# A change to a kernel

A Trainium2 kernel in raw Bass. Each change is traced through the code before it is run; then its result is given, and at the end why.

## The inputs

From the reference program:

~~~python
kernel_name = 'mk_gnn_resnorm_d4_gnn_r8_47b7a5'
~~~

The reference program's inputs, by name, type and shape:

~~~text
x: float32 [12500, 64]
src: int32 [412500]
dst: int32 [412500]
edge_attr_32: float32 [412500, 32]
edge_type_64: int32 [412500]
edge_weight1: float32 [412500, 1]
L0_gnn_basis: float32 [64, 64, 64]
L0_gnn_comp: float32 [64, 64]
L0_gnn_bias: float32 [64]
L0_gnn_res_w: float32 [64, 64]
L0_gnn_res_b: float32 [64]
L0_gnn_gamma: float32 [64]
L0_gnn_beta: float32 [64]
L1_gnn_W1: float32 [64, 128]
L1_gnn_b1: float32 [128]
L1_gnn_W2: float32 [128, 64]
L1_gnn_b2: float32 [64]
L2_gnn_mW1: float32 [160, 128]
L2_gnn_mb1: float32 [128]
L2_gnn_mW2: float32 [128, 64]
L2_gnn_mb2: float32 [64]
L2_gnn_uW1: float32 [128, 128]
L2_gnn_ub1: float32 [128]
L2_gnn_uW2: float32 [128, 64]
L2_gnn_ub2: float32 [64]
~~~

## The kernel

This version passes the check below. Parts that the changes do not touch are left out, as marked.

~~~python
import numpy as np
import concourse.bass as bass
from concourse import mybir
from contextlib import ExitStack
F32 = mybir.dt.float32
I32 = mybir.dt.int32
BF16 = mybir.dt.bfloat16
ALU = mybir.AluOpType
ACT = mybir.ActivationFunctionType
AX = mybir.AxisListType
N = 12500
E = 412500
P = 128
NT = 98
NP = NT * P
LAST = N - (NT - 1) * P
K = 26
EB = K * P
NB = 124
NR = 64
NQ = 7
ACCW = NP + P
NPAD = NB * EB - E
FAR = 1 << 20
GRP = [(g * 4, min(4, NT - g * 4)) for g in range((NT + 3) // 4)]
EPS = 1e-5
def build(nc, x, xT, meta, dstp, wgt, efT, base, ident, iota, basis, compT, l0v, res_wT,
          W1, l1b1, W2, l1b2, mW1, mb1, mW2, mb2, uW1, ub1, uW2, ub2, out):
    ctx = ExitStack()
    with ctx:
# ... lines 31 to 43 left out
        basei = sb("basei", [P, NB + 1], I32)
        basef = sb("basef", [P, NB + 1])
        X = sb("X", [P, NT * 64])
        Z = sb("Z", [P, NT * 65])
        deg = sb("deg", [P, NT])
        flagi = sb("flagi", [1, 1], I32)
        pcol = sb("pcol", [P, 1])
        dinv = sb("dinv", [P, NT])
        st1 = sb("st1", [P, NT])
        st2 = sb("st2", [P, NT])
        acc = sb("acc", [P, ACCW])
# ... lines 55 to 58 left out
        big = sb("big", [P, 4 * K * P])
        G = [big[:, j * K * P:(j + 1) * K * P] for j in range(2)]
        OH = [big[:, (j + 2) * K * P:(j + 3) * K * P] for j in range(2)]
        mt = [sb(f"mt{j}", [P, 3 * K], I32) for j in range(2)]
        wg = [sb(f"wg{j}", [P, K]) for j in range(2)]
        ix = [sb(f"ix{j}", [P, K], I32) for j in range(2)]
        rel = [sb(f"rel{j}", [P, K]) for j in range(2)]
# ... lines 66 to 69 left out
        B3 = [big[:, NT * 64 * q:NT * 64 * (q + 1)].rearrange("p (t f) -> p t f", f=64) for q in range(2)]
        def bc_f(v, t=NT, f=64):
            return v.unsqueeze(2).to_broadcast([P, t, f])
        def bc_t(v, t, f):
            return v.unsqueeze(1).to_broadcast([P, t, f])
# ... lines 75 to 79 left out
        def edge_phase(body):
            names = ["sa", "sb", "st", "sv", "su", "sn", "sz", "sl", "sq", "sr", "sx", "sw", "sk",
                     "m0", "m1", "acc", "ix", "pool", "rel", "oh", "mul", "pe",
# ... lines 83 to 95 left out
        def chain(eng, sem):
            n = [0]
            def link(ins):
                n[0] += 1
                ins.then_inc(sem, 1)
                eng.wait_ge(sem, n[0])
            return link
        def vec(i, n=64):
            return vb[:, i * 128:i * 128 + n]
        V_BIAS, V_RESB, V_GAM, V_BET, V_B1, V_B2, V_MB1, V_MB2, V_UB2 = range(9)
        def setup(sm, block, s):
            bas = big[0:64, 0:8192].rearrange("b (i o) -> b o i", o=64)
            cT = OH[1][0:64, 0:64]
            @block.sync
            def _(e):
                for h in range(2):
                    e.dma_start(big[0:64, 4096 * h:4096 * (h + 1)], basis).then_inc(sm["w"], 16)
                loads = [(pcol[:, :], iota[0:1, :].rearrange("a b -> b a")), (X[:, :], x), (idt[:, :], ident),
                         (io[:, :], iota), (basei[:, :], base.to_broadcast([P, NB + 1]))]
                for d, sr in loads:
                    e.dma_start(d, sr).then_inc(sm["l"], 16)
                e.wait_ge(sm["l"], 16 * len(loads))
                e.sem_inc(sm["go"], 1)
            @block.scalar
            def _(e):
                e.dma_start(cT, compT).then_inc(sm["w"], 16)
                loads = [(vec(i), l0v[i:i + 1, :].to_broadcast([P, 64])) for i in range(4)]
                loads += [(vec(V_B1, 128), l1b1.to_broadcast([P, 128])), (vec(V_B2), l1b2.to_broadcast([P, 64])),
                          (vec(V_MB1, 128), mb1.to_broadcast([P, 128])), (vec(V_MB2), mb2.to_broadcast([P, 64])),
                          (vec(V_UB2), ub2.to_broadcast([P, 64]))]
                for d, sr in loads:
                    e.dma_start(d, sr).then_inc(sm["v"], 16)
                e.wait_ge(sm["v"], 16 * len(loads))
            @block.tensor
            def _(e):
                e.wait_ge(sm["w"], 48)
                for o in range(64):
                    nc.tensor.matmul(PS[o // 8][:, (o % 8) * 64:(o % 8) * 64 + 64],
                                     bas[:, o, :], cT, start=True, stop=True)
            @block.vector
            def _(e):
                nc.vector.memset(ones[:, :], 1.0)
                e.wait_ge(sm["go"], 1)
                nc.vector.tensor_copy(basef[:, :], basei[:, :])
        phase(["w", "l", "go", "v"], setup)
        def ytab(sm, block, s):
            def loc(name, shape, dt=F32):
                return s.enter_context(nc.sbuf_tensor(name, shape, dt))
            xt = [loc(f"xt{q}", [P, 4 * P]) for q in range(2)]
            xr = loc("xr", [P, 4 * P])
            xh = loc("xh", [P, 4 * P], BF16)
            xA = [loc(f"xA{q}", [P, 4 * P], BF16) for q in range(2)]
            xB = [loc(f"xB{q}", [P, 4 * P], BF16) for q in range(2)]
            R = [loc(f"R{q}", [P, 4096], BF16) for q in range(3)]
            st = [OH[0], G[0], OH[1], G[1]]
            Wt = [big[:, c * 512:(c + 1) * 512].rearrange("p (r o) -> p r o", o=8) for c in range(8)]
            R3 = [R[q][:, :].rearrange("p (r o) -> p r o", o=64) for q in range(3)]
            da = acc[:, 0:NB * K]
            di = acc[:, NB * K:2 * NB * K].bitcast(I32)
            cnt = st1[:, 0:1]
            H = 2048
            LO, HI = slice(0, 64), slice(64, P)
            def wps(c):
                return PS[c][:, :].rearrange("p (o r) -> p r o", r=64)
            def store(e, t):
                for h in range(2):
                    u = 2 * t + h
                    e.wait_ge(sm["cv"], 2 * (u + 1))
                    e.wait_ge(sm["ca"], 2 * (u + 1))
                    e.dma_start(Yd[t * P:(t + 1) * P, h * H:(h + 1) * H], st[u % 4][:, 0:H]).then_inc(sm[f"y{u % 4}"], 16)
            @block.sync
            def _(e):
                def load(g):
                    t0, n = GRP[g]
                    if g >= 2:
                        e.wait_ge(sm["sp"], 7 * (g - 1))
                    for h in (LO, HI):
                        e.dma_start(xt[g % 2][h, 0:n * P], xT[:, t0 * P:(t0 + n) * P]).then_inc(sm[f"x{g % 2}"], 16)
                load(0)
                load(1)
                e.dma_start(di, dstp).then_inc(sm["d"], 16)
                for t in range(NT):
                    if t % 4 == 2 and t // 4 + 2 < len(GRP):
                        load(t // 4 + 2)
                    store(e, t)
                for u in range(4):
                    e.wait_ge(sm[f"y{u}"], 16 * len(range(u, 2 * NT, 4)))
            @block.gpsimd
            def _(e):
                link = chain(e, sm["sp"])
                for g, (t0, n) in enumerate(GRP):
                    a = slice(0, n * P)
                    e.wait_ge(sm[f"x{g % 2}"], 32 * (g // 2 + 1))
                    if g >= 2:
                        e.wait_ge(sm["m"], 8 * (GRP[g - 2][0] + 4))
                    v = xt[g % 2]
                    link(nc.gpsimd.tensor_copy(xA[g % 2][LO, a], v[LO, a]))
                    link(nc.gpsimd.tensor_copy(xB[g % 2][LO, a], v[LO, a]))
                    link(nc.gpsimd.tensor_copy(xh[HI, a], v[HI, a]))
                    link(nc.gpsimd.tensor_tensor(xr[HI, a], v[HI, a], xh[HI, a], ALU.subtract))
                    link(nc.gpsimd.tensor_copy(xA[g % 2][HI, a], xr[HI, a]))
                    link(nc.gpsimd.tensor_tensor(xr[HI, a], xr[HI, a], xA[g % 2][HI, a], ALU.subtract))
                    link(nc.gpsimd.tensor_copy(xB[g % 2][HI, a], xr[HI, a]))
                e.wait_ge(sm["d"], 16)
                d3 = di.rearrange("p (b k) -> p b k", k=K)
                a3 = da.rearrange("p (b k) -> p b k", k=K)
                link(nc.gpsimd.tensor_copy(a3, d3))
                link(nc.gpsimd.tensor_tensor(a3, a3, basef[:, 0:NB].unsqueeze(2).to_broadcast([P, NB, K]), ALU.subtract))
                link(nc.gpsimd.tensor_scalar(da, da, 63.5, None, ALU.subtract))
# ... lines 205 to 210 stand in the diff
                for t in range(NT):
                    e.wait_ge(sm["sp"], 7 * (t // 4 + 1))
                    q, a = (t // 4) % 2, slice((t % 4) * P, (t % 4 + 1) * P)
                    for c in range(8):
                        if t:
                            e.wait_ge(sm["cv" if c % 2 == 0 else "ca"], 4 * (t - 1) + c // 2 + 1)
                        o = slice(c * 512, (c + 1) * 512)
                        nc.tensor.matmul(PS[c][:, :], xA[q][:, a], R[0][:, o], start=True, stop=False)
                        nc.tensor.matmul(PS[c][:, :], xA[q][:, a], R[1][:, o], start=False, stop=False)
# ... lines 220 to 229 stand in the diff
                            e.wait_ge(sm[f"y{u % 4}"], 16 * (u // 4))
                        e.wait_ge(sm["m"], 8 * t + c + 1)
                        copy(st[u % 4][:, (c % 4) * 512:(c % 4) * 512 + 512], PS[c][:, :]).then_inc(sm[sem], 1)
            @block.vector
            def _(e):
                for c in range(9):
                    if c < 8:
                        e.wait_ge(sm["w0"], c + 1)
                        nc.vector.tensor_tensor(Wt[c], wps(c), R3[0][:, :, 8 * c:8 * c + 8],
                                                ALU.subtract).then_inc(sm["w1"], 1)
                    if c:
                        o = slice(8 * c - 8, 8 * c)
                        e.wait_ge(sm["w2"], c)
# ... lines 243 to 255 stand in the diff
                    if c < 8:
                        nc.scalar.activation(R3[0][:, :, 8 * c:8 * c + 8], wps(c), ACT.Copy).then_inc(sm["w0"], 1)
                    if 1 <= c < 9:
                        e.wait_ge(sm["w1"], c)
                        nc.scalar.activation(R3[1][:, :, 8 * c - 8:8 * c], Wt[c - 1], ACT.Copy).then_inc(sm["w2"], 1)
# ... lines 261 to 267 stand in the diff
            def body(sm, block, s):
                gv = [G[j][:, 0:K * F].rearrange("p (k f) -> p k f", f=F) for j in range(2)]
                oh = [OH[j][:, :].rearrange("p (k n) -> p k n", n=P) for j in range(2)]
                def sync(e):
                    def load(b, j):
                        e.dma_start(mt[j][:, :], meta[b]).then_inc(sm[f"m{j}"], 16)
                        if typed:
                            e.dma_start(wg[j][:, :], wgt[b]).then_inc(sm[f"m{j}"], 16)
                    load(0, 0)
                    with e.Fori(0, NB // 2, 1) as i:
                        for j in range(2):
                            e.wait_ge(sm["acc"], 2 * i + j + 2)
                            load(2 * i + j + 1, 1 - j)
                    for j in range(2):
                        e.wait_ge(sm[f"m{j}"], (32 if typed else 16) * (NB // 2 + 1 - j))
                def gpsimd(e):
                    with e.Fori(0, NB // 2, 1) as i:
                        for j in range(2):
                            e.wait_ge(sm["acc"], 2 * i + j + 1)
                            if typed:
                                e.wait_ge(sm["ix"], 2 * i + j + 1)
                            else:
                                e.wait_ge(sm[f"m{j}"], 16 * i + 16)
                            e.sem_inc(sm["pool"], 1)
                            idx = ix[j] if typed else mt[j]
                            for k in range(K):
                                e.indirect_dma_start(
                                    gv[j][:, k, 0:64], None, table,
                                    bass.IndirectOffsetOnAxis(ap=idx[:, k:k + 1], axis=0)).then_inc(sm[f"g{j}"], 16)
                def vector(e):
                    e.sem_inc(sm["acc"], 2)
                    def prep(b, j, n):
                        e.wait_ge(sm[f"m{j}"], (32 if typed else 16) * n)
                        if typed:
                            nc.vector.scalar_tensor_tensor(out=ix[j][:, :], in0=mt[j][:, 0:K], scalar=float(NR),
                                                           in1=mt[j][:, 2 * K:3 * K], op0=ALU.mult,
                                                           op1=ALU.add).then_inc(sm["ix"], 1)
                        nc.vector.tensor_scalar(rel[j][:, :], mt[j][:, K:2 * K], basef[:, bass.ds(b, 1)], None,
                                                ALU.subtract).then_inc(sm["rel"], 1)
                        e.wait_ge(sm["rel"], b + 1)
                        nc.vector.tensor_tensor(oh[j], bc_t(io[:, :], K, P), bc_f(rel[j][:, :], K, P),
                                                ALU.is_equal).then_inc(sm["oh"], 1)
                    if typed:
                        for j in range(2):
                            nc.vector.memset(gv[j][:, :, 64:65], 1.0)
                    prep(0, 0, 1)
                    with e.Fori(0, NB // 2, 1) as i:
                        for j in range(2):
                            b = 2 * i + j
                            prep(b + 1, 1 - j, i + 1 + j)
                            if typed:
                                e.wait_ge(sm[f"g{j}"], 16 * K * i + 16 * K)
                                nc.vector.tensor_tensor(gv[j][:, :, 0:64], gv[j][:, :, 0:64],
                                                        bc_f(wg[j][:, :], K, 64), ALU.mult).then_inc(sm["mul"], 1)
                            at = e.value_load(basei[0:1, bass.ds(b, 1)], min_val=0, max_val=N - 1)
                            e.wait_ge(sm["pe"], b + 1)
                            e.wait_ge(sm["acc"], b + 2)
                            dst = acc[0:F, bass.ds(at, P)]
                            nc.vector.tensor_tensor(dst, dst, PS[j][0:F, 0:P], ALU.add).then_inc(sm["acc"], 1)
                def tensor(e):
                    with e.Fori(0, NB // 2, 1) as i:
                        for j in range(2):
                            e.wait_ge(sm["oh"], 2 * i + j + 1)
                            if typed:
                                e.wait_ge(sm["mul"], 2 * i + j + 1)
                            else:
                                e.wait_ge(sm[f"g{j}"], 16 * K * i + 16 * K)
                            e.wait_ge(sm["acc"], 2 * i + j + 1)
                            for k in range(K):
                                last = nc.tensor.matmul(PS[j][0:F, 0:P], gv[j][:, k, :], oh[j][:, k, :],
                                                        start=(k == 0), stop=(k == K - 1))
                            last.then_inc(sm["pe"], 1)
                choose(sm, block, {"sync": sync, "gpsimd": gpsimd, "vector": vector, "tensor": tensor},
                       general(sm, table, typed, False))
            edge_phase(body)
        def choose(sm, block, fast, slow):
            engines = {"sync": block.sync, "gpsimd": block.gpsimd, "vector": block.vector,
                       "tensor": block.tensor, "scalar": block.scalar}
            for name in engines:
                def run(e, name=name):
                    v = e.value_load(flagi[0:1, 0:1], min_val=0, max_val=NB * EB)
# ... lines 349 to 355 left out
        def general(sm, table, typed, wide):
# ... lines 357 to 365 left out
            def chunks(e, f):
                with e.Fori(0, NB, 1) as b:
                    with e.Fori(0, K, 1) as k:
                        f(b, k, b * K + k)
            def tiles(e, f):
                with e.Fori(0, NT, 1) as t:
                    f(t)
            def sync(e):
# ... lines 374 to 378 left out
                else:
                    e.sem_inc(sm["sw"], 16)
                def f(b, k, c):
                    e.wait_ge(sm["sk"], c + 1)
                    e.dma_start(mI, meta[b].rearrange("p (s k) -> p s k", k=K)[:, :, bass.ds(k, 1)],
# ... lines 384 to 387 left out
                e.wait_ge(sm["sk"], NB * K + 1)
# ... lines 389 to 391 left out
                tiles(e, g)
                e.wait_ge(sm["sl"], NT * 16)
            def gpsimd(e):
                e.sem_inc(sm["sk"], 1)
                e.wait_ge(sm["sw"], 16 * 5)
                e.wait_ge(sm["sx"], 1)
                def f(b, k, c):
                    e.wait_ge(sm["sb"], c + 1)
                    e.sem_inc(sm["sq"], 1)
# ... lines 401 to 406 left out
                    e.sem_inc(sm["sq"], 1)
                    e.indirect_dma_start(Ad, bass.IndirectOffsetOnAxis(ap=iO, axis=0), new, None).then_inc(sm["sc"], 16)
                    e.wait_ge(sm["sc"], c * 16 + 16)
                    e.sem_inc(sm["sk"], 1)
                chunks(e, f)
            def tensor(e):
                def f(b, k, c):
# ... lines 414 to 420 left out
                    else:
                        e.wait_ge(sm["sg"], c * 16 + 16)
                        e.wait_ge(sm["sr"], c * L + L)
# ... lines 424 to 430 left out
                tiles(e, g)
            def vector(e):
                ready = chain(e, sm["sz"])
# ... lines 434 to 438 left out
                e.sem_inc(sm["sx"], 1)
                def f(b, k, c):
                    n = [0]
                    def link(ins):
                        n[0] += 1
                        ins.then_inc(sm["sr"], 1)
                        e.wait_ge(sm["sr"], c * L + n[0])
                    e.wait_ge(sm["sa"], c * 48 + 48)
                    if typed:
                        nc.vector.scalar_tensor_tensor(out=iS, in0=mI[:, 0:1], scalar=float(NR), in1=mI[:, 2:3],
                                                       op0=ALU.mult, op1=ALU.add)
# ... lines 450 to 453 left out
                    nc.vector.tensor_copy(dB, dF.to_broadcast([P, P])).then_inc(sm["sb"], 1)
                    e.wait_ge(sm["st"], c + 1)
                    link(nc.vector.tensor_scalar(S, PS[0][:, 0:P], dF, None, ALU.is_equal))
                    link(nc.vector.tensor_tensor(tmp, S, LT, ALU.mult))
                    link(nc.vector.tensor_reduce(cN, tmp, AX.X, ALU.add))
                    link(nc.vector.tensor_scalar(cN, cN, 0.0, None, ALU.is_gt))
                    link(nc.vector.scalar_tensor_tensor(out=oF, in0=pcol[:, :], scalar=float(NP), in1=dF,
                                                        op0=ALU.add, op1=ALU.subtract))
                    link(nc.vector.tensor_tensor(oF, oF, cN, ALU.mult))
# ... lines 463 to 469 left out
                    elif typed:
                        nc.vector.tensor_scalar(msg[:, 0:64], msg[:, 0:64], wS, None, ALU.mult).then_inc(sm["sv"], 1)
# ... lines 472 to 475 left out
                def g(t):
                    e.wait_ge(sm["st"], t + (NB * K + 1))
                    dst = acc[0:F, bass.ds(t * P, P)]
                    nc.vector.tensor_tensor(dst, dst, PS[3][0:F, 0:P], ALU.add).then_inc(sm["sx"], 1)
                tiles(e, g)
            return {"sync": sync, "gpsimd": gpsimd, "tensor": tensor, "vector": vector}
        PT = 14
        NPC = NT // PT
        PC = [slice(p * PT, (p + 1) * PT) for p in range(NPC)]
        ON_POOL = 2
        def ln_vector(e, link, sm, src, d, sq, pre=None):
            def step(p):
                if p < NPC:
# ... lines 489 to 492 left out
                    nc.vector.scalar_tensor_tensor(out=d[:, c, :], in0=bc_f(st1[:, c], PT), scalar=-1.0 / 64,
                                                   in1=src[:, c, :], op0=ALU.mult, op1=ALU.add).then_inc(sm["ld"], 1)
# ... lines 495 to 497 left out
                if p == NPC:
                    nc.vector.tensor_scalar(st2[:, :], st2[:, :], 1.0 / 64, EPS, ALU.mult, ALU.add).then_inc(sm["v"], 1)
# ... lines 500 to 506 left out
        def dense0(sm, block, s):
# ... lines 508 to 524 left out
            def _(e):
                nc.gpsimd.tensor_tensor(x3, x3, bc_t(vec(V_BET), NT, 64), ALU.add).then_inc(sm["xb"], 1)
                e.wait_ge(sm["dr"], 1)
                for p in range(NPC - ON_POOL, NPC):
                    nc.gpsimd.tensor_tensor(z3[:, PC[p], :], B3[1][:, PC[p], :], bc_f(dr[:, PC[p]], PT),
                                            ALU.mult).then_inc(sm["tp"], 1)
                for p in range(NPC):
                    last = nc.gpsimd.tensor_tensor(x3[:, PC[p], :], B3[1][:, PC[p], :], bc_f(st2[:, PC[p]], PT), ALU.mult)
                last.then_inc(sm["xb"], 1)
            @block.tensor
            def _(e):
                e.wait_ge(sm["w"], 32)
                e.wait_ge(sm["one"], 1)
                def stat(t0, n, src, bank, first, last):
                    full = n - 1 if t0 + n == NT else n
                    ins = nc.tensor.matmul(PS[bank][:, 0:full * 64], ones[:, :], src[:, t0:t0 + full, :],
                                           start=first, stop=last and full == n)
                    if full < n:
                        ins = nc.tensor.matmul(PS[bank][:, full * 64:n * 64], ones[0:LAST, :], src[0:LAST, NT - 1, :],
                                               start=first, stop=last)
                    return ins
                for g, (t0, n) in enumerate(GRP):
# ... lines 547 to 550 left out
                    for t in range(n):
                        nc.tensor.transpose(PS[PA[g % 3]][:, t * P:t * P + 65],
                                            acc[0:65, (t0 + t) * P:(t0 + t + 1) * P], idt[0:65, 0:65])
# ... lines 554 to 571 left out
            def _(e):
                link = chain(e, sm["d"])
                nc.vector.memset(xt[64:65, :, :], 1.0).then_inc(sm["one"], 1)
                for g, (t0, n) in enumerate(GRP):
# ... lines 576 to 579 left out
                    nc.vector.tensor_copy(deg[:, t0:t0 + n].unsqueeze(2), a[:, :, 64:65])
# ... lines 581 to 587 left out
                link(nc.vector.tensor_scalar(bn[0], bn[0], 1.0 / N, None, ALU.mult))
                for p in range(NPC):
                    nc.vector.tensor_tensor(z3[:, PC[p], :], z3[:, PC[p], :], bc_t(bn[0], PT, 64),
                                            ALU.subtract).then_inc(sm["bd"], 1)
# ... lines 592 to 595 left out
                nc.vector.tensor_scalar(bn[1], bn[1], 1.0 / N, EPS, ALU.mult, ALU.add).then_inc(sm["v"], 1)
                e.wait_ge(sm["r"], 1)
                link(nc.vector.reciprocal(bn[1], bn[1]))
                link(nc.vector.tensor_tensor(bn[1], bn[1], vec(V_GAM), ALU.mult))
                e.wait_ge(sm["xb"], 1)
                def pre(p):
                    c = PC[p]
                    link(nc.vector.tensor_tensor(z3[:, c, :], z3[:, c, :], bc_t(bn[1], PT, 64), ALU.mult))
# ... lines 604 to 609 left out
                nc.vector.tensor_tensor(dr, st2[:, :], dinv[:, :], ALU.mult).then_inc(sm["dr"], 1)
                e.wait_ge(sm["dr"], 1)
                nc.vector.tensor_copy(z65[:, :, 64:65], dg1.unsqueeze(2))
                for p in range(NPC - ON_POOL):
                    nc.vector.tensor_tensor(z3[:, PC[p], :], B3[1][:, PC[p], :], bc_f(dr[:, PC[p]], PT),
                                            ALU.mult).then_inc(sm["tv"], 1)
                nc.vector.memset(acc[0:64, NP:ACCW], 0.0)
# ... lines 617 to 653 left out
        def acc_copies(e, sm, F):
            for g, (t0, n) in enumerate(GRP):
                e.wait_ge(sm["at"], g + 1)
                nc.scalar.activation(acc[0:F, t0 * P:(t0 + n) * P], PS[6 + g % 2][0:F, 0:n * P],
                                     ACT.Copy).then_inc(sm["ac"], 1)
        def dense1(sm, block, s):
            hT = [OH[1][:, 512 * q:512 * q + 512] for q in range(2)]
            d2 = OH[0][:, 0:NT]
            NG = len(GRP)
            def back(e, g):
                t0, n = GRP[g]
                e.wait_ge(sm["t"], g + 1)
                nc.vector.tensor_copy(acc[0:64, t0 * P:(t0 + n) * P], PS[4 + g % 2][0:64, 0:n * P]).then_inc(sm["c"], 1)
# ... lines 667 to 680 left out
            def _(e):
                e.wait_ge(sm["w"], 48)
                def first(g):
# ... lines 684 to 686 left out
                    nc.tensor.matmul(PS[g % 2][:, 0:n * P], wA[0:65, 0:128], acc[0:65, t0 * P:(t0 + n) * P],
# ... lines 688 to 710 left out
            def _(e):
                link = chain(e, sm["a"])
                link(nc.vector.tensor_tensor(d2, dinv[:, :], dinv[:, :], ALU.mult))
                for g, (t0, n) in enumerate(GRP):
                    e.wait_ge(sm["q"], g + 1)
                    r = PS[2 + g % 2][:, 0:n * 64].rearrange("p (t f) -> p t f", f=64)
                    nc.vector.tensor_tensor(z3[:, t0:t0 + n, :], r, bc_f(d2[:, t0:t0 + n], n, 64),
                                            ALU.mult).then_inc(sm["z"], 1)
# ... lines 719 to 729 left out
            def _(e):
                nc.gpsimd.memset(acc[0:64, NP:ACCW], 0.0)
        def dense1b(sm, block, s):
            xT2 = [wB[:, :], wC[:, :]]
            pq = [G[0][:, 1024 * q:1024 * q + 1024].rearrange("p (t f) -> p t f", f=256) for q in range(3)]
            sq3 = big[:, 3200:3200 + NT * 64].rearrange("p (t f) -> p t f", f=64)
# ... lines 736 to 753 left out
            def _(e):
                for g, (t0, n) in enumerate(GRP):
                    if g >= 2:
                        e.wait_ge(sm["ev"], g - 1)
                    for t in range(n):
                        last = nc.tensor.transpose(PS[g % 2][:, t * P:t * P + 64], acc[0:64, (t0 + t) * P:(t0 + t + 1) * P],
# ... lines 760 to 786 left out
            def _(e):
                link = chain(e, sm["d"])
                for v in (OH[1][:, 3000:3000 + P], wA[64:128, :], wB[64:128, :], wC[64:128, :]):
                    nc.vector.memset(v, 0.0).then_inc(sm["zq"], 1)
                for g, (t0, n) in enumerate(GRP):
                    e.wait_ge(sm["pe"], g + 1)
                    a = PS[g % 2][:, 0:n * P].rearrange("p (t f) -> p t f", f=P)[:, :, 0:64]
                    nc.vector.tensor_tensor(z3[:, t0:t0 + n, :], a, bc_f(dinv[:, t0:t0 + n], n, 64),
                                            ALU.mult).then_inc(sm["ev"], 1)
# ... lines 796 to 804 left out
                e.sem_inc(sm["dr"], 1)
                for p in range(NPC - ON_POOL):
                    nc.vector.tensor_tensor(x3[:, PC[p], :], z3[:, PC[p], :], bc_f(st2[:, PC[p]], PT),
                                            ALU.mult).then_inc(sm["tv"], 1)
# ... lines 809 to 816 left out
            def _(e):
                nc.gpsimd.tensor_tensor(x3, x3, bc_t(vec(V_B2), NT, 64), ALU.add).then_inc(sm["xb"], 1)
                e.wait_ge(sm["dr"], 1)
                e.wait_ge(sm["ev"], NG)
                for p in range(NPC - ON_POOL, NPC):
                    nc.gpsimd.tensor_tensor(x3[:, PC[p], :], z3[:, PC[p], :], bc_f(st2[:, PC[p]], PT),
                                            ALU.mult).then_inc(sm["tp"], 1)
                nc.gpsimd.memset(acc[:, :], 0.0)
            @block.scalar
            def _(e):
# ... lines 827 to 829 left out
                def xcopy(g):
# ... lines 831 to 834 left out
                    nc.scalar.activation(xT2[g % 2][0:64, 0:n * P], PS[g % 2][0:64, 0:n * P], ACT.Copy).then_inc(sm["xc"], 1)
                xcopy(0)
                for g, (t0, n) in enumerate(GRP):
# ... lines 838 to 843 left out
                    nc.scalar.activation(pq[g % 3][:, 0:n, 0:128], b, ACT.Copy).then_inc(sm["ep"], 1)
        def wide(sm, block, s):
# ... lines 846 to 851 left out
            CH = [list(range(4 * q, min(4 * q + 4, K))) for q in range(NQ)]
            EFL = [(32 * (q % 4), 4 * q, 4 * (q // 4), len(CH[q])) for q in range(NQ)]
            FW = 16 * (NQ + 1)
            def sync(e):
# ... lines 856 to 865 left out
                with e.Fori(0, NB // 2, 1) as i:
                    for j in range(2):
                        e.wait_ge(sm["acc"], 2 * i + j + 2)
                        load(2 * i + j + 1, 1 - j)
                for j in range(2):
                    e.wait_ge(sm[f"m{j}"], 16 * (NB // 2 + 1 - j))
                    e.wait_ge(sm[f"f{j}"], FW * (NB // 2 + 1 - j))
            def gpsimd(e):
                with e.Fori(0, NB // 2, 1) as i:
                    for j in range(2):
                        e.wait_ge(sm["acc"], 2 * i + j + 1)
                        e.wait_ge(sm[f"m{j}"], 16 * i + 16)
                        e.sem_inc(sm["pool"], 1)
                        for k in range(K):
# ... lines 880 to 882 left out
            def vector(e):
                e.sem_inc(sm["acc"], 2)
                def prep(b, j, n):
                    e.wait_ge(sm[f"m{j}"], 16 * n)
                    nc.vector.tensor_scalar(rel[j][:, :], mt[j][:, K:2 * K], basef[:, bass.ds(b, 1)], None,
                                            ALU.subtract).then_inc(sm["rel"], 1)
                    e.wait_ge(sm["rel"], b + 1)
                    nc.vector.tensor_tensor(oh[j], bc_t(io[:, :], K, P), bc_f(rel[j][:, :], K, P),
                                            ALU.is_equal).then_inc(sm["oh"], 1)
                prep(0, 0, 1)
                with e.Fori(0, NB // 2, 1) as i:
                    for j in range(2):
                        b = 2 * i + j
                        prep(b + 1, 1 - j, i + 1 + j)
                        e.wait_ge(sm[f"g{j}"], 16 * K * i + 16 * K)
# ... lines 898 to 906 left out
                        e.wait_ge(sm["acc"], b + 2)
                        dst = acc[:, bass.ds(at, P)]
                        nc.vector.tensor_tensor(dst, dst, PS[4 + j][:, 0:P], ALU.add).then_inc(sm["acc"], 1)
            def scalar(e):
                with e.Fori(0, NB // 2, 1) as i:
                    for j in range(2):
                        b = 2 * i + j
                        def tr(q):
# ... lines 915 to 918 left out
                            nc.scalar.activation(oT[:, q % 2, 0:n], PS[q % 2][:, 0:n], ACT.Copy).then_inc(sm["oT"], 1)
# ... lines 920 to 926 left out
            def tensor(e):
                e.wait_ge(sm["w"], 64)
                with e.Fori(0, NB // 2, 1) as i:
                    for j in range(2):
# ... lines 931 to 935 left out
                        def agg(q):
                            e.wait_ge(sm["hd"], NQ * b + q + 1)
                            for c, k in enumerate(CH[q]):
                                last = nc.tensor.matmul(PS[4 + j][:, 0:P], hid[:, q % 3, c * P:(c + 1) * P], oh[j][:, k, :],
                                                        start=(k == 0), stop=(k == K - 1))
# ... lines 941 to 943 left out
                        e.wait_ge(sm["acc"], b + 1)
# ... lines 945 to 964 left out
        def dense2(sm, block, s):
# ... lines 966 to 972 left out
            xu, sq3 = B3[0], acc[:, 0:NT * 64].rearrange("p (t f) -> p t f", f=64)
# ... lines 974 to 977 left out
            def _(e):
                for d, sr in ((mW, mW2), (wA[:, 0:128], uW1), (u2, uW2), (ubc, ub1)):
                    e.dma_start(d, sr).then_inc(sm["w"], 16)
# ... lines 981 to 985 left out
            def _(e):
                e.wait_ge(sm["w"], 64)
                def first(g):
# ... lines 989 to 991 left out
                    for t in range(n):
                        last = nc.tensor.matmul(PS[g % 2][:, t * 64:t * 64 + 64], acc[:, (t0 + t) * P:(t0 + t + 1) * P],
# ... lines 994 to 1024 left out
            def _(e):
                for g, (t0, n) in enumerate(GRP):
# ... lines 1027 to 1029 left out
                    nc.gpsimd.tensor_tensor(c[:, 0:n, 64:128], bc_f(deg[:, t0:t0 + n], n, 64),
                                            bc_t(vec(V_MB2), n, 64), ALU.mult)
# ... lines 1032 to 1035 left out
                for p in range(NPC - ON_POOL, NPC):
                    nc.gpsimd.tensor_tensor(x3[:, PC[p], :], z3[:, PC[p], :], bc_f(st2[:, PC[p]], PT),
                                            ALU.mult).then_inc(sm["tp"], 1)
            @block.vector
            def _(e):
                link = chain(e, sm["d"])
# ... lines 1042 to 1066 left out
                link(nc.vector.tensor_scalar(st1[:, :], st2[:, :], EPS, None, ALU.subtract))
                e.sem_inc(sm["sv"], 1)
                e.wait_ge(sm["r"], 1)
                link(nc.vector.reciprocal(st2[:, :], st2[:, :]))
                link(nc.vector.tensor_tensor(dr, st2[:, :], dg1, ALU.mult))
                link(nc.vector.tensor_tensor(st1[:, :], st1[:, :], dr, ALU.mult))
                link(nc.vector.tensor_tensor(st1[:, :], st1[:, :], dr, ALU.mult))
# ... lines 1074 to 1076 left out
                link(nc.vector.tensor_tensor(st2[:, :], st2[:, :], dr, ALU.mult))
                e.sem_inc(sm["dr"], 1)
                for p in range(NPC - ON_POOL):
                    nc.vector.tensor_tensor(x3[:, PC[p], :], z3[:, PC[p], :], bc_f(st2[:, PC[p]], PT),
                                            ALU.mult).then_inc(sm["tv"], 1)
            @block.scalar
            def _(e):
                e.wait_ge(sm["w"], 64)
                def two(g):
# ... lines 1086 to 1089 left out
                    nc.scalar.activation(cT[g % 2][:, 0:n * P], PS[2 + g % 2][:, 0:n * P], ACT.Copy).then_inc(sm["c2"], 1)
# ... lines 1091 to 1119 left out
def _blocks(a, fill):
    full = np.full(((NB + 1) * EB,), fill, a.dtype)
    full[:E] = a.reshape(-1)
    return full.reshape(NB + 1, K, P).transpose(0, 2, 1)
def kernel(**inputs):
# ... lines 1125 to 1130 left out
    ef = np.zeros(((NB + 1) * EB, 32), np.float32)
    ef[:E] = g["edge_attr_32"]
    base = np.zeros((1, NB + 1), np.int32)
    base[0, :NB] = g["dst"][::EB]
    arrays = {
        "x": xp.reshape(NT, P, 64).transpose(1, 0, 2).reshape(P, NT * 64),
        "xT": xp.T,
        "meta": np.concatenate([src, dst, typ], axis=2),
        "dstp": dst[:NB].transpose(1, 0, 2).reshape(P, NB * K),
        "wgt": _blocks(g["edge_weight1"], 0),
"efT": ef.reshape(NB + 1, K, P, 32).transpose(0, 1, 3, 2),
# ... lines 1142 to 1167 left out
    args["out"] = nc.dram_tensor("out_0", (P, NT, 64), F32, kind="ExternalOutput").ap()
# ... lines 1169 to 1172 left out
~~~

## The check

Each version is built for the chip and then run in the instruction-level simulator with its race detector on. The run must end, and the outputs must be finite and agree with the reference within bounds. A version can fail by a data race, a semaphore race, a deadlock, NaN or inf, wrong values, a read of memory that it has not written, or a refusal by the build. The simulator fills memory that was never written with NaN and refuses most reads of bytes that still belong to an earlier tile.

## Change 1, to the kernel above

~~~diff
--- before.py
+++ after.py
@@ -205,6 +205,8 @@
                 link(nc.gpsimd.tensor_tensor(da, da, da, ALU.mult))
                 link(nc.gpsimd.tensor_scalar(da, da, 4100.0, None, ALU.is_gt))
                 e.sem_inc(sm["fl"], 1)
+                e.wait_ge(sm["fc"], 1)
+                nc.gpsimd.memset(acc[:, :], 0.0)
             @block.tensor
             def _(e):
                 e.wait_ge(sm["ws"], 9)
@@ -220,10 +222,11 @@
                         nc.tensor.matmul(PS[c][:, :], xB[q][:, a], R[2][:, o], start=False,
                                          stop=True).then_inc(sm["m"], 1)
                 e.wait_ge(sm["fc"], 1)
+                e.wait_ge(sm["cv"], 4 * NT)
                 nc.tensor.matmul(PS[0][:, 0:1], ones[:, :], cnt, start=True, stop=True).then_inc(sm["fm"], 1)
-            def evac(e, par, sem, copy):
+            def evac(e, par, sem, copy, tiles):
                 e.wait_ge(sm["ws"], 9)
-                for t in range(NT):
+                for t in tiles:
                     for c in range(par, 8, 2):
                         u = 2 * t + c // 4
                         if u >= 4 and c % 4 == par:
@@ -243,13 +246,12 @@
                         nc.vector.tensor_tensor(Wt[c - 1][LO], Wt[c - 1][LO], R3[1][LO, :, o],
                                                 ALU.subtract).then_inc(sm["w3"], 1)
                 nc.vector.tensor_copy(R[2][HI, :], R[0][HI, :]).then_inc(sm["ws"], 1)
-                evac(e, 0, "cv", nc.vector.tensor_copy)
+                evac(e, 0, "cv", nc.vector.tensor_copy, range(NT - 8))
                 e.wait_ge(sm["fl"], 1)
                 nc.vector.tensor_reduce(cnt, da, AX.X, ALU.add).then_inc(sm["fc"], 1)
+                evac(e, 0, "cv", nc.vector.tensor_copy, range(NT - 8, NT))
                 e.wait_ge(sm["fm"], 1)
                 nc.vector.tensor_scalar(flagi[:, :], PS[0][0:1, 0:1], float(NPAD), None, ALU.subtract)
-                e.wait_ge(sm["fc"], 1)
-                nc.vector.memset(acc[:, :], 0.0)
             @block.scalar
             def _(e):
                 for c in range(10):
@@ -261,7 +263,7 @@
                     if c >= 2:
                         e.wait_ge(sm["w3"], c - 1)
                         nc.scalar.activation(R3[2][LO, :, 8 * c - 16:8 * c - 8], Wt[c - 2][LO], ACT.Copy).then_inc(sm["ws"], 1)
-                evac(e, 1, "ca", lambda d, sr: nc.scalar.activation(d, sr, ACT.Copy))
+                evac(e, 1, "ca", lambda d, sr: nc.scalar.activation(d, sr, ACT.Copy), range(NT))
         phase(["w0", "w1", "w2", "w3", "ws", "x0", "x1", "sp", "d", "fl", "fc", "fm", "m", "cv", "ca", "y0", "y1", "y2", "y3"], ytab)
         def narrow(table, typed):
             F = 65 if typed else 64
~~~

### Trace

1. The diff, hunk by hunk.
 - Pool: after `sem_inc(sm["fl"], 1)` it gains `wait_ge(sm["fc"], 1)` and a memset of all of `acc` (12672 columns).
 - Tensor: before the `cnt` matmul into `PS[0][:, 0:1]` it gains `wait_ge(sm["cv"], 4 * NT)`, i.e. 392.
 - `evac` takes a `tiles` range in place of `range(NT)`.
 - Vector: evacuates `range(NT - 8)`, then waits on `fl` and reduces `da` into `cnt`, then evacuates `range(NT - 8, NT)`, then waits on `fm`. Its own `fc` wait and `acc` memset are gone.
 - Scalar: passes `range(NT)`, so it is unchanged.

2. The memset on Pool. `da` is acc columns 0:3224 and `di` is 3224:6448. Is the reduce of `da` finished before the memset writes? `tensor_reduce(cnt, da, ...)` carries `then_inc(sm["fc"], 1)`, and Pool waits for fc 1. Pool's own writes of `da` go through `link`, which waits on `sp` after each one. The DMA into `di` is covered by `wait_ge(sm["d"], 16)`. The target is SBUF, which Pool may write. Closed by the `fc` wait.

3. The `cnt` matmul and PS[0]. The last tile's bank 0 is read by Vector at t = 97, c = 0. The evacuation of that tile ends at cv = 4 * 98 = 392, and the new wait asks for exactly 392. `cnt` is ready at fc = 1. Vector then reads PS[0] after `fm`. Memory order closes here.

4. The split of `evac`. For t in 0..89 Vector takes c = 0, 2, 4, 6, each copy adding one to `cv`. First trip: t = 0 gives cv 1..4. Middle: t = 45 ends at 184. Last before the split: t = 89 ends at cv = 360. Vector then stops at `e.wait_ge(sm["fl"], 1)`. Can `fl` be reached with cv held at 360?

5. What `fl` needs. Pool increments `fl` after its whole loop over `GRP`, which has 25 groups, the last being g = 24 with (96, 2). For g >= 2 it runs `e.wait_ge(sm["m"], 8 * (GRP[g - 2][0] + 4))`.
 - g = 2: GRP[0][0] = 0, so m >= 32, tiles 0..3.
 - g = 23: GRP[21][0] = 84, so m >= 704, tiles 0..87. This is reachable.
 - g = 24: GRP[22][0] = 88, so m >= 736, tiles 0..91 all multiplied.

6. What Tensor can reach with cv = 360. Before each bank's first matmul, for t > 0, it waits for `"cv" if c % 2 == 0 else "ca"` at `4 * (t - 1) + c // 2 + 1`.
 - t = 90, c = 0: cv >= 357. c = 6: cv >= 4 * 89 + 3 + 1 = 360. Tile 90 therefore completes; `then_inc(sm["m"], 1)` is inside the c loop, so m = 8 * 91 = 728.
 - t = 91, c = 0: cv >= 4 * 90 + 0 + 1 = 361. Only Vector's copy of tile 90, bank 0, gives that value.
 Tile 90 is first in the second `evac` range, 90..97, behind the `fl` wait. So m stays at 728, below 736.

7. Is there another source for the missing counts? Scalar's `evac(e, 1, "ca", ...)` increments only `ca`, and Vector is the only caller with `"cv"`. `m` comes only from the matmul inside Tensor's c loop. `fl` has the single `sem_inc` after Pool's loop. The cycle is:
 - Vector waits for fl = 1.
 - Pool at g = 24 waits for m >= 736.
 - Tensor at t = 91, c = 0 waits for cv >= 361.
 - The copy that would raise cv to 361 stands behind Vector's wait.
 None of these depends on timing. Before the change Vector evacuated all 98 tiles before waiting on `fl`, so the cycle did not exist.

8. Remaining places.
 - The load of group 24 is issued by sync at t = 90, after `sp` >= 7 * 23 = 161, which Pool reaches with g = 22 done. It is not the blocker.
 - Staging slots: t = 90 uses u = 180 and 181, slots 0 and 1. Scalar can still copy tile 90's odd banks, but `store` for u = 180 needs cv >= 362, so sync stops too.
 - The new Pool memset and the `cnt` matmul are never reached.

9. Weighing. The memory accesses moved by the change are ordered by `fc`, `cv` and `fm`. The split point is one tile too early: Vector must evacuate through tile 90 before Pool's last group can pass, but its first range ends at tile 89. The resulting three-engine cycle is met on every schedule in `ytab`, before any output exists. The forecast is a deadlock.

Verdict before the run: it deadlocks (chance of passing: 2 in 100).

### Result

The version deadlocked.

~~~text
DeadlockException: Deadlock detected!
simulate(): machine quiescent with 50 timeline(s) still parked — deadlock:
  core 0 I-1216: parked on SemWait { wait: SyncWait { sync_type: semaphore, id: 116, ant_name: Some("m"), wait_mode: sem_ge_imm, wait_value: Some(736), wait_reg: None }, receive_overhead_ns: 35 }
  core 0 I-4244: parked on SemWait { wait: SyncWait { sync_type: semaphore, id: 117, ant_name: Some("cv"), wait_mode: sem_ge_imm, wait_value: Some(361), wait_reg: None }, receive_overhead_ns: 29 }
[cut]
~~~

## Trying a fix

Steps 5 to 9 found it. I-1216 is Pool's `m` wait for 736 at g = 24; I-4244 is Tensor's `cv` wait for 361 at t = 91. Tile 91's last even bank needs cv = 364, so both `evac` ranges must meet at `NT - 7`.

~~~diff
--- before.py
+++ after.py
@@ -247,8 +247,8 @@
                                                 ALU.subtract).then_inc(sm["w3"], 1)
                 nc.vector.tensor_copy(R[2][HI, :], R[0][HI, :]).then_inc(sm["ws"], 1)
-                evac(e, 0, "cv", nc.vector.tensor_copy, range(NT - 8))
+                evac(e, 0, "cv", nc.vector.tensor_copy, range(NT - 7))
                 e.wait_ge(sm["fl"], 1)
                 nc.vector.tensor_reduce(cnt, da, AX.X, ALU.add).then_inc(sm["fc"], 1)
-                evac(e, 0, "cv", nc.vector.tensor_copy, range(NT - 8, NT))
+                evac(e, 0, "cv", nc.vector.tensor_copy, range(NT - 7, NT))
                 e.wait_ge(sm["fm"], 1)
                 nc.vector.tensor_scalar(flagi[:, :], PS[0][0:1, 0:1], float(NPAD), None, ALU.subtract)
~~~

The first range now ends with tile 90 at cv = 364, so Tensor finishes tile 91, m reaches 736 and Pool can raise `fl`. The second range adds 28 copies, giving 392. The boundary has no spare tile, but Scalar and the stores can also pass tile 90. The remaining risk is a race hidden in the moved reduce or memset; `fc`, `cv` and `fm` appear to order both. A pass is expected. Chance of passing: 93 in 100.

The patched version passed the check.

The run passed, as forecast, and confirms that both ranges meeting at `NT - 7` let `fl` be raised; the patched version was not run on a chip. The patch cures the fault and adds no wait. It gives up one tile of the tail behind the reduce. Tensor still stops at t = 92, which needs `cv` >= 365, until Vector passes its `fl` wait. The section above says that both ranges must meet at `NT - 7`, which is stricter than the code asks: the waits on `m` and `cv` allow that split or any later one, and `NT - 7` is the earliest that leaves the cycle open.

## Why change 1 failed

The deciding rule comes from the code: a wait must not stand ahead of an increment that its own satisfaction needs. The kernel before the change had the same Pool and Tensor waits, but Vector evacuated all 98 tiles before it waited on `fl`. A chip would be harmed: these waits form the same closed cycle there (not run).

The trace in hindsight. The forecast was right, by the real cause. Steps 4 to 7 decided it, and they hold. Recounting gives the same values, including `sp` >= 161 for the load at t = 90 and `cv` >= 362 for the store of u = 180. The memory orders closed in steps 2 and 3 could not be tested by the failing run. The patched version keeps the `fc` wait before the memset and the `cv` wait before the `cnt` matmul, and raises no race in the simulator.

To carry over. When a wait is moved into the middle of an evacuation loop, compute the increments given before it and the largest count that the awaited engine's chain needs before it can signal; here the producer's last group needed one tile more than the split allowed.
